# A change to a kernel

A Trainium2 kernel in raw Bass. Each change is traced through the code before it is run; then its result is given, and at the end why.

## The inputs

From the reference program:

~~~python
kernel_name = 'mk_pixart_resid_d1_seqx_r4_c5c29e'
~~~

The reference program's inputs, by name, type and shape:

~~~text
x: float32 [8, 256, 512]
ctx_2048: float32 [8, 256, 512]
itok_B_779_1933: int32 [8]
L0_ffn_gate_w: float32 [512, 8]
L0_ffn_w1: float32 [8, 512, 2048]
L0_ffn_b1: float32 [8, 2048]
L0_ffn_w2: float32 [8, 2048, 512]
L0_ffn_b2: float32 [8, 512]
L0_ffn_wd: float32 [8, 512, 32]
L0_ffn_wu: float32 [8, 32, 512]
L0_ffn_sw1: float32 [512, 2048]
L0_ffn_sb1: float32 [2048]
L0_ffn_sw2: float32 [2048, 512]
L0_ffn_sb2: float32 [512]
L0_ffn_swd: float32 [512, 32]
L0_ffn_swu: float32 [32, 512]
~~~

## The kernel

This version passes the check below. Parts that the changes do not touch are left out, as marked.

~~~python
from contextlib import ExitStack
import concourse.bass as bass
from concourse import mybir
import numpy as np
F32 = mybir.dt.float32
BF16 = mybir.dt.bfloat16
I32 = mybir.dt.int32
ALU = mybir.AluOpType
ACT = mybir.ActivationFunctionType
X_AXIS = mybir.AxisListType.X
P = 128
B, C, L = 8, 256, 512
T, D = B * C, L
HEADS, HD = 8, 32
GROUPS = T // P
GH = P // HD
QT = L // P
SCALE = 1.0 / (64 ** 0.5 * float(np.log(20)))
EPS = 1e-5
E, TOPK, RANK = 8, 2, 32
F = 4 * D
CAP = int(T * 1.25 / E)
SLOTS = TOPK * CAP
CH = SLOTS // P
KB, FB = D // P, F // P
PASS = 256
GPP = PASS // P
# ... lines 28 to 31 left out
        self.sem, self.step, self.value = sem, step, 0
    def now(self):
        return self, self.value
class Queue:
    def __init__(self):
        self.items, self.passed = [], {}
    def wait(self, *marks):
        for signal, value in marks:
            if self.passed.get(signal, 0) < value:
                self.passed[signal] = value
                self.items.append((None, signal.sem, value, None))
    def do(self, instruction, *args, done=None, **kwargs):
        self.items.append((instruction, args, kwargs, done))
        if done is not None:
            done.value += done.step
            return done.now()
    def issue(self, engine):
        for instruction, a, b, done in self.items:
# ... lines 50 to 55 left out
def build(nc, x, ctx_in, itok, gate_w, w1, b1, w2, b2, wd, wu, sw1, sb1, sw2, sb2, swd, swu, out):
    stack = ExitStack()
    with stack:
        def sb(name, shape, dt):
            return stack.enter_context(nc.sbuf_tensor(name, shape, dt))
        def signal(name, step=1):
            return Signal(stack.enter_context(nc.semaphore(name)), step)
        def dma_signal(name):
            return signal(name, 16)
        pe, act, dve, pool, sp = Queue(), Queue(), Queue(), Queue(), Queue()
        mm, tr = nc.tensor.matmul, nc.tensor.transpose
        dv, ac, gp = nc.vector, nc.scalar, nc.gpsimd
# ... lines 68 to 71 left out
        w1h, w1l = sb("w1h", [P, KB, F], BF16), sb("w1l", [P, KB, F], BF16)
        w2h, w2l = sb("w2h", [P, FB, D], BF16), sb("w2l", [P, FB, D], BF16)
# ... lines 74 to 77 left out
        hh, hl = (hidden[:, k * FB * SLOTS:(k + 1) * FB * SLOTS].rearrange("p (f n) -> p f n", n=SLOTS) for k in range(2))
        hf = [sb(f"hf{i}", [P, SLOTS], F32) for i in range(2)]
# ... lines 80 to 84 left out
        before = sb("before", [P, P], BF16)
# ... lines 86 to 88 left out
        sb1rows, sb1cols = sb("sb1rows", [FB, P], F32), sb("sb1cols", [P, FB], F32)
# ... lines 90 to 109 left out
        NX, NS = 4, 4
        xin = [at(f"xin{i}", [P, L], F32, 4) for i in range(NX)]
        cin = [at(f"cin{i}", [P, L], F32, 4) for i in range(2)]
        xn = at("xn", [P, L], F32, 4)
        routing_start = offset[0]
        QS = [at(f"QS{i}", [P, GH, L], BF16, 2) for i in range(NS)]
        KS = [at(f"KS{i}", [P, GH, L], BF16, 2) for i in range(NS)]
        VT = [at(f"VT{i}", [P, 2, QT, P], BF16, 2) for i in range(2)]
        prob = [at(f"prob{i}", [P, L], F32, 4) for i in range(3)]
        shh, shl = (hidden[:, k * FB * PASS:(k + 1) * FB * PASS].rearrange("p (f n) -> p f n", n=PASS) for k in range(2))
        NPH = 8
        spare = hidden[:, 2 * FB * PASS:2 * FB * PASS + 2 * NPH * L].rearrange("p (n l) -> p n l", l=L)
        ph = [spare[:, i, :] for i in range(NPH)]
# ... lines 123 to 126 left out
        rden = at("rden", [P, L], F32, 4)
# ... lines 128 to 130 left out
        stat = at("stat", [P, 2, 6], F32, 4)
        mv = at("mv", [P, 2, 4], F32, 4)
# ... lines 133 to 136 left out
        NST = 3
        stage = [at(f"stage{i}", [P, 2048], F32, 4) for i in range(NST)]
        xg = at("xg", [P, CH, 2 * D], BF16, 2)
        eth = [at(f"eth{i}", [P, KB, SLOTS], BF16, 2) for i in range(2)]
        etl = [at(f"etl{i}", [P, KB, SLOTS], BF16, 2) for i in range(2)]
        PB = stack.enter_context(nc.psum_tensor("banks", [P, 8, 512], F32))
        def bank(i):
            return PB[:, i, :]
        s_const = signal("s_const")
        s_pool = signal("s_pool")
        s_dve = signal("s_dve")
        s_act = signal("s_act")
        s_small = dma_signal("s_small")
        def fill(view, value):
            pool.do(gp.memset, view, value, done=s_pool)
            pool.wait(s_pool.now())
        small = []
        small.append(sp.do(nc.sync.dma_start, scale_i[:, :], itok.rearrange("(a b) -> a b", a=1).partition_broadcast(P).rearrange("p a b -> p (a b)"), done=s_small))
        small.append(sp.do(nc.sync.dma_start, gate[:, :, :], gate_w.rearrange("(k p) e -> p k e", p=P), done=s_small))
        small.append(sp.do(nc.sync.dma_start, b1rows[:, :], b1.rearrange("e (c p) -> (e c) p", p=P), done=s_small))
        small.append(sp.do(nc.sync.dma_start, sb1rows[:, :], sb1.rearrange("(c p) -> c p", p=P), done=s_small))
        small.append(sp.do(nc.sync.dma_start, b2f[0:E, :], b2, done=s_small))
        small.append(sp.do(nc.sync.dma_start, b2f[E:E + 1, :], sb2.rearrange("(a d) -> a d", a=1), done=s_small))
        loaded_small = small[-1]
        fill(ident[:, :], 0.0)
        pool.do(gp.affine_select, out=ident[:, :], in_=ident[:, :], compare_op=ALU.not_equal, fill=1.0,
                base=0, pattern=[[-1, P]], channel_multiplier=1, done=s_pool)
        pool.wait(s_pool.now())
        pool.do(gp.tensor_copy, identb[:, :], ident[:, :], done=s_const)
        fill(before[:, :], 0.0)
        pool.do(gp.affine_select, out=before[:, :], in_=before[:, :], compare_op=ALU.is_ge, fill=1.0,
# ... lines 168 to 175 left out
        for i in range(NS):
            fill(KS[i][96:P, :, :], 1.0)
        constants = s_pool.now()
        for queue in (dve, pe, act):
            queue.wait(s_const.now(), constants)
        s_scale = signal("s_scale")
        dve.wait(loaded_small)
        m = dve.do(dv.tensor_copy, scale_f[:, :], scale_i[:, :], done=s_dve)
        act.wait(m)
        m = act.do(ac.activation, scales[:, :], scale_f[:, :], ACT.Ln, done=s_act)
        dve.wait(m)
        m_scale = dve.do(dv.tensor_scalar, scales[:, :], scales[:, :], SCALE, None, ALU.mult, done=s_scale)
        act.wait(m_scale)
        def step(*args, **kwargs):
# ... lines 190 to 195 stand in the diff
        m_b2 = step(dv.tensor_tensor, b2parts[:, 2, :], b2f[:, :], b2parts[:, 1, :], ALU.subtract)
        s_bias = signal("s_bias")
        s_biasc = signal("s_biasc")
        pe.wait(loaded_small)
        pe.do(tr, bank(3)[:, 0:P], b1rows[:, :], ident[:, :])
        m = pe.do(tr, bank(3)[:, P:P + FB], sb1rows[:, :], ident[0:FB, 0:FB], done=s_bias)
        dve.wait(m)
        dve.do(dv.tensor_copy, b1cols[:, :], bank(3)[:, 0:P], done=s_biasc)
        m_biascols = dve.do(dv.tensor_copy, sb1cols[:, :], bank(3)[:, P:P + FB], done=s_biasc)
        act.wait(m_biascols)
        s_x = [dma_signal(f"s_x{i}") for i in range(NX)]
        s_c = [dma_signal(f"s_c{i}") for i in range(2)]
        s_rstd = signal("s_rstd")
        s_split = signal("s_split")
# ... lines 210 to 220 stand in the diff
        s_gate, s_logit, s_xt = signal("s_gate"), signal("s_logit"), signal("s_xt")
        x_loaded, c_loaded, split_done, khi_done, stacked, vt_done = {}, {}, {}, {}, {}, {}
# ... lines 223 to 237 stand in the diff
                sp.wait(x2_done[g - NX], x1_stored[g - NX])
            x_loaded[g] = sp.do(nc.sync.dma_start, xin[g % NX][:, :], x_rows[rows, :], done=s_x[g % NX])
            if g >= 2:
                sp.wait(split_done[g - 2], khi_done[g - 2])
            c_loaded[g] = sp.do(nc.sync.dma_start, cin[g % 2][:, :], ctx_rows[rows, :], done=s_c[g % 2])
        def prepare(g):
            s, part = g % NS, split[g % 2]
            if g >= 2:
                dve.wait(stacked[g - 2])
# ... lines 247 to 269 stand in the diff
            for k in range(2):
                for t in range(QT):
                    at_ = (k * QT + t) * P
                    pe.do(tr, view[:, at_:at_ + P], split[g % 2][:, 2 + k, t * P:t * P + P], identb[:, :],
                          done=s_vt if (k, t) == (1, QT - 1) else None)
            vt_done[g] = s_vt.now()
            act.wait(vt_done[g])
            if g >= 2:
                act.wait(pv_done[g - 2])
            bank_free[b] = act.do(ac.activation, VT[g % 2][:, :, :, :].rearrange("p a t c -> p (a t c)"), view[:, :],
                                  ACT.Copy, done=s_vtc)
            vtc_done[g] = bank_free[b]
        pv_done, vtc_done = {}, {}
        def score_max(g, i, b):
            h, t = divmod(i, QT)
            s = g % NS
            pe.wait(stacked[g], bank_free[b])
            m = pe.do(mm, bank(b), QS[s][0:96, h, t * P:t * P + P], KS[s][0:96, h, :], start=True, stop=True, done=s_S)
            dve.wait(m)
            bank_free[b] = dve.do(dv.reduce_max, rowmax[g % 2][:, i:i + 1], bank(b), X_AXIS, done=s_max)
        def max_rows(g, b):
# ... lines 291 to 295 left out
            step(dv.tensor_scalar, MS[:, :, 0], mx, -1.0, None, ALU.mult)
            m = dve.do(dv.scalar_tensor_tensor, MS[:, :, 1], mx, -1.0, MS[:, :, 0], ALU.mult, ALU.subtract, done=s_ms)
            pe.wait(m, bank_free[b])
            for t in range(QT):
                for h in range(GH):
                    last = (t, h) == (QT - 1, GH - 1)
                    pe.do(mm, bank(b)[HD * h:HD * h + HD, t * P:t * P + P], MS[:, h * QT + t, :], identb[:, :],
                          start=True, stop=True, done=s_mrow if last else None)
            mrow_done[g] = s_mrow.now()
            act.wait(mrow_done[g])
            for h in range(GH):
                act.do(ac.activation, QS[s][96:P, h, :], bank(b)[HD * h:HD * h + HD, :], ACT.Copy, done=s_mrowc)
            bank_free[b] = s_mrowc.now()
            mrowc_done[g] = bank_free[b]
        mrowc_done = {}
        tick = {"st": 0}
        ph_mark, pl_mark, ph_read = {}, {}, {}
        def exponentials(g, i, b):
            t, h = divmod(i, GH)
            s, n = g % NS, tick["st"]
            tick["st"] += 1
            pe.wait(stacked[g], mrowc_done[g], bank_free[b])
            m = pe.do(mm, bank(b), KS[s][:, h, t * P:t * P + P], QS[s][:, h, :], start=True, stop=True, done=s_ST)
            act.wait(m)
            if n >= 3:
                act.wait(ph_mark[n - 3], pl_mark[n - 3])
# ... lines 322 to 331 stand in the diff
            if i == GH * QT - 1:
                st_done[g] = s_ST.now()
# ... lines 334 to 340 stand in the diff
            opened = set()
            for k, (b, part, src) in enumerate(work):
                for h in range(GH):
                    cols = slice(HD * h, HD * h + HD)
                    lhsT = ones[:, 0:HD] if part is None else v[:, part, t, cols]
                    last = (k, h) == (len(work) - 1, GH - 1)
                    pe.do(mm, bank(b)[cols, :], lhsT, src[(n0 + h) % NPH],
                          start=t == 0 and b not in opened, stop=t == QT - 1 and k >= 3, done=s_pv if last else None)
                opened.add(b)
            for h in range(GH):
                ph_read[n0 + h] = s_pv.now()
            if t == QT - 1:
# ... lines 353 to 382 stand in the diff
            x2 = x2s[g % 2]
            pe.wait(x2_done[g], bank_free[b])
            for k in range(KB):
                pe.do(tr, bank(b)[:, k * P:k * P + P], x2[:, k * P:k * P + P], ident[:, :], done=s_x2t if k == KB - 1 else None)
            x2t_done[g] = s_x2t.now()
            act.wait(x2t_done[g])
            if g:
                act.wait(xt_ready[g - 1], gate_done[g - 1])
            m = act.do(ac.activation, x2t[:, :, :].rearrange("p k t -> p (k t)"), bank(b), ACT.Copy, done=s_x2tc)
            pe.wait(m)
            for k in range(KB):
                pe.do(mm, bank(b)[:, 0:E], x2t[:, k, :], gate[:, k, :], start=k == 0, stop=k == KB - 1,
                      done=s_gate if k == KB - 1 else None)
            gate_done[g] = s_gate.now()
            hi, lo = xth[p % 2][:, :, col:col + P], xtl[p % 2][:, :, col:col + P]
            dve.wait(m)
            if p >= 2:
                dve.wait(pass_up_done[p - 2])
            step(dv.tensor_copy, hi, x2t[:, :, :])
            xt_ready[g] = dve.do(dv.tensor_tensor, lo, x2t[:, :, :], hi, ALU.subtract, done=s_xt)
            dve.wait(gate_done[g])
# ... lines 404 to 409 stand in the diff
        gelu_mark, h_split, low_done, y_stored = {}, {}, {}, {}
        low_read = {}
        last_down = [constants]
        w1_ready, w2_ready, wd_ready, wu_ready = {}, {}, {}, {}
        def rank_features(x_hi, x_lo, halves, units):
            n = count["rank"]
            count["rank"] += 1
            b0 = units[count["up"] % len(units)]
            count["up"] += 1
            pe.wait(wd_ready["now"], *[bank_free[b0 + j] for j in range(len(halves))])
            for j, (c0, w) in enumerate(halves):
                k = 0
                for weights, data in ((wdh, x_hi), (wdh, x_lo), (wdl, x_hi)):
                    for kb in range(KB):
                        k += 1
                        pe.do(mm, bank(b0 + j)[0:WIDE, 0:w], weights[:, kb, :], data[:, kb, c0:c0 + w],
                              start=k == 1, stop=k == 3 * KB, done=s_up if (j, k) == (len(halves) - 1, 3 * KB) else None)
            act.wait(s_up.now())
            w, total = halves[0][1], sum(w for _, w in halves)
            if n:
                act.wait(low_done[n - 1])
            m = act.do(ac.activation, lowf[:, 0:total].rearrange("p (j w) -> p j w", w=w), PB[0:WIDE, b0:b0 + len(halves), 0:w],
                       ACT.Gelu, done=s_gelu)
            for j in range(len(halves)):
                bank_free[b0 + j] = m
            o = low[n % 2]
            dve.wait(m)
            if n >= 2:
                dve.wait(low_read[n - 2])
# ... lines 439 to 445 stand in the diff
            pe.wait(w1_ready["now"][fb // 4], *[bank_free[b0 + j] for j in range(len(halves))])
            f0 = fb * P
            k = 0
            for weights, data in ((w1h, x_hi), (w1h, x_lo), (w1l, x_hi)):
                for kb in range(KB):
                    k += 1
                    for j, (c0, w) in enumerate(halves):
                        pe.do(mm, bank(b0 + j)[:, 0:w], weights[:, kb, f0:f0 + P], data[:, kb, c0:c0 + w],
# ... lines 454 to 469 stand in the diff
            count["down"] += 1
            b = ybanks[n % len(ybanks)]
            cols = slice(c * P, c * P + P)
            pe.wait(bank_free[b], low_done[rank_n], wu_ready["now"])
            pe.do(mm, bank(b), low[rank_n % 2][:, cols], wus[:, :], start=True, stop=False)
            for fb in range(FB):
                pe.wait(h_split[first_up + fb], w2_ready["now"][fb // 4])
                for k, (a, w) in enumerate(((hh, w2h), (hh, w2l), (hl, w2h))):
# ... lines 478 to 485 stand in the diff
        s_stage = [dma_signal(f"s_stage{i}") for i in range(NST)]
        s_wd, s_wu = dma_signal("s_wd"), dma_signal("s_wu")
        s_rankb = dma_signal("s_rankb")
# ... lines 489 to 495 stand in the diff
            sp.wait(*stage_free.get(i, []))
# ... lines 497 to 514 stand in the diff
            dve.wait(m, written_over)
            for j in range(3):
                step(dv.tensor_copy, wdh[:, :, j * RANK:(j + 1) * RANK], wdf[:, :, :])
            for j in range(3):
                step(dv.tensor_tensor, wdl[:, :, j * RANK:(j + 1) * RANK], wdf[:, :, :], wdh[:, :, j * RANK:(j + 1) * RANK], ALU.subtract)
            stage_free["wd"] = [s_dve.now()]
            wd_ready["now"] = s_dve.now()
        def rank_up_weights(w, bias_row, written_over):
            sp.wait(written_over, m_b2, *stage_free.get("wu", []))
            for j in range(3):
                sp.do(nc.sync.dma_start, wuf[j * RANK:(j + 1) * RANK, :], w, done=s_wu)
            wu_loaded = s_wu.now()
            for j in range(3):
                sp.do(nc.sync.dma_start, wus[96 + j:97 + j, :], b2parts[bias_row:bias_row + 1, j, :], done=s_rankb)
            dve.wait(wu_loaded, written_over)
            step(dv.tensor_copy, wus[0:WIDE, :], wuf[:, :])
            m = step(dv.tensor_tensor, wus[64:96, :], wuf[64:96, :], wus[64:96, :], ALU.subtract)
            stage_free["wu"] = [m]
            dve.wait(s_rankb.now())
            wu_ready["now"] = m
            pe.wait(s_rankb.now())
# ... lines 536 to 546 stand in the diff
            yield
        added = {}
        def store_shared(p, c):
            def store(n, b):
                y = yout[n % 3]
                m = act.do(ac.activation, y[:, :], bank(b), ACT.Copy, scale=0.2, done=s_y)
                rows = slice((p * GPP + c) * P, (p * GPP + c) * P + P)
                pool.wait(m, x1_stored[p * GPP + c])
                return m, pool.do(gp.dma_start, out[rows, :], y[:, :], accum_op=ALU.add, done=s_yst[n % 3])
            return store
        FFN_BANKS = [6, 7]
        pass_state = {}
        def shared_up(p):
            hi, lo = xth[p % 2], xtl[p % 2]
            pe.wait(*[xt_ready[p * GPP + i] for i in range(GPP)])
            halves = [(0, PASS)]
            r = rank_features(hi, lo, halves, FFN_BANKS)
# ... lines 564 to 570 stand in the diff
            first, r = pass_state[p]
            for c in range(GPP):
# ... lines 573 to 608 stand in the diff
            for _ in main:
                owed += ratio
                while owed >= 1:
                    owed -= 1
                    next(other, None)
            for _ in other:
                pass
        PV_BANKS = [(4, 5), (2, 3)]
# ... lines 617 to 624 stand in the diff
            up = shared_up(p) if p >= 0 else iter(())
            down = shared_down(p) if p >= 0 else iter(())
            if p == 0:
                for _ in weights:
                    pass
            together(without_exponentials(w) if w <= LAST else iter(()), up, 17 / 16)
            together(with_exponentials(w) if w < LAST else iter(()), down, 1)
        offset[0] = routing_start
        probs = at("probs", [P, GROUPS, E], F32, 4)
        key = at("key", [P, GROUPS, E], F32, 4)
        onehot = at("onehot", [P, GROUPS, TOPK, E], F32, 4)
        onehotb = at("onehotb", [P, GROUPS, TOPK * E], BF16, 2)
        earlier = at("earlier", [P, GROUPS, TOPK * E], BF16, 2)
        chosen = at("chosen", [P, GROUPS, TOPK * E], F32, 4)
        rank_of_e = at("rank_of_e", [P, E], F32, 4)
        first_slot = at("first_slot", [P, E], F32, 4)
        red = at("red", [P, GROUPS], F32, 4)
        rsum = at("rsum", [P, GROUPS], F32, 4)
        weight = at("weight", [P, GROUPS, TOPK], F32, 4)
        place = at("place", [P, GROUPS, TOPK], F32, 4)
        place0 = at("place0", [P, GROUPS, TOPK], F32, 4)
        keep = at("keep", [P, GROUPS, TOPK], F32, 4)
        slot_of = at("slot_of", [P, GROUPS, TOPK], I32, 4)
        entry = at("entry", [P, GROUPS, TOPK, 2], I32, 4)
        empty = at("empty", [P, E * CH, 2], I32, 4)
        zrows = at("zrows", [P, 2 * D], BF16, 2)
        attention_over = [s_pv.now(), s_ST.now(), s_x2t.now(), s_logit.now(), s_xt.now(), s_out.now(),
                          s_x2r.now(), s_ph.now(), s_pl.now(), s_mrowc.now(), s_gate.now()]
        attention_over += [s.now() for s in s_x1st + s_x2st + s_stack]
        pool.wait(*attention_over)
        s_iota = signal("s_iota")
        s_fill = dma_signal("s_fill")
        pool.do(gp.iota, rank_of_e[:, :], pattern=[[-1, E]], base=E, channel_multiplier=0,
                allow_small_or_imprecise_dtypes=True, done=s_iota)
        pool.do(gp.iota, first_slot[:, :], pattern=[[SLOTS, E]], base=0, channel_multiplier=0,
                allow_small_or_imprecise_dtypes=True, done=s_iota)
        pool.do(gp.memset, empty[:, :, 1], 0, done=s_iota)
        pool.do(gp.iota, empty[:, :, 0], pattern=[[0, E * CH]], base=T, channel_multiplier=1, done=s_iota)
        for k in range(TOPK):
            pool.do(gp.iota, entry[:, :, k, 0], pattern=[[P, GROUPS]], base=0, channel_multiplier=1, done=s_iota)
        pool.do(gp.memset, zrows[:, :], 0.0, done=s_iota)
        iotas = s_iota.now()
        sp.wait(iotas)
        sp.do(nc.sync.dma_start, table.rearrange("(e p c) two -> p e (c two)", p=P, c=CH),
              empty[:, :, :].rearrange("p (e c) two -> p e (c two)", e=E), done=s_fill)
        sp.do(nc.sync.dma_start, xn_rows[T:T + P, :], zrows[:, :], done=s_fill)
        sp.do(nc.sync.dma_start, out[T:T + P, :], zrows[:, :].bitcast(F32), done=s_fill)
        filled = s_fill.now()
        def wide(ap):
            return ap.unsqueeze(2).to_broadcast([P, GROUPS, E])
        def over_groups(ap):
            return ap.unsqueeze(1).to_broadcast([P, GROUPS, E])
# ... lines 677 to 679 left out
        m = step(dv.tensor_tensor, probs[:, :, :], lg, wide(red[:, :]), ALU.subtract)
        act.wait(m)
        m = act.do(ac.activation, probs[:, :, :], probs[:, :, :], ACT.Exp, done=s_act)
        dve.wait(m)
        step(dv.tensor_reduce, rsum[:, :], probs[:, :, :], X_AXIS, ALU.add)
        step(dv.reciprocal, rsum[:, :], rsum[:, :])
# ... lines 686 to 699 left out
        pe.wait(s_dve.now(), bank_free[7])
# ... lines 701 to 708 left out
        bank_free[7] = s_dve.now()
# ... lines 710 to 717 left out
        step(dv.tensor_scalar, slot_of[:, :, 1], place[:, :, 1], float(CAP), None, ALU.add)
# ... lines 719 to 721 left out
        for g in range(GROUPS):
            for k in range(TOPK):
                pool.do(gp.indirect_dma_start, out=table, out_offset=bass.IndirectOffsetOnAxis(ap=slot_of[:, g, k:k + 1], axis=0),
                        in_=entry[:, g, k, :], in_offset=None, bounds_check=E * SLOTS - 1, oob_is_err=False, done=s_scatter)
        s_table = dma_signal("s_table")
        sp.wait(s_scatter.now())
        m_slots = sp.do(nc.sync.dma_start, slots[:, :, :, :].rearrange("p e c two -> p e (c two)"),
                        table.rearrange("(e p c) two -> p e (c two)", p=P, c=CH), done=s_table)
        s_gather = dma_signal("s_gather")
        s_et, s_etc_h, s_etc_l = signal("s_et"), signal("s_etc_h"), signal("s_etc_l")
        HALVES = [(0, CAP), (CAP, CAP)]
        E_UNITS, E_YBANKS, E_TR = [0, 2], [4, 5], [6, 7]
        attention_over += [s_up.now(), m_slots, s_dve.now()]
        rows_stored = [s.now() for s in s_x2st]
        for queue in (pe, act, dve, pool, sp):
            queue.wait(*attention_over)
        expert_x, et_read = {}, {}
        def gather(e):
# ... lines 740 to 742 left out
            for c in range(CH):
                pool.do(gp.indirect_dma_start, out=xg[:, c, :], out_offset=None, in_=xn_rows,
# ... lines 745 to 748 left out
        def transpose_slots(e):
# ... lines 750 to 753 left out
            for c in range(CH):
                b = E_TR[c % 2]
                pe.wait(bank_free[b])
                view = bank(b).bitcast(BF16)
# ... lines 758 to 760 left out
                dst = slice(c * P, c * P + P)
                src = view.rearrange("p (a k t) -> p a k t", a=2, k=KB)
                act.wait(m)
                mh = act.do(ac.activation, eth[e % 2][:, :, dst], src[:, 0], ACT.Copy, done=s_etc_h)
                act.wait(mh)
                ml = act.do(ac.activation, etl[e % 2][:, :, dst], src[:, 1], ACT.Copy, done=s_etc_l)
                bank_free[b] = ml
            et_mark[e] = s_et.now()
            expert_x[e] = [s_etc_h.now(), s_etc_l.now()]
        def store_expert(e, c):
            def store(n, b):
                y = yout[n % 3]
                act.wait(m_slots)
                m = act.do(ac.activation, y[:, :], bank(b), ACT.Copy, scale=slots[:, e, c, 1:2].bitcast(F32), done=s_y)
                pool.wait(m, filled, *[s.now() for s in s_yst])
                return m, pool.do(gp.indirect_dma_start, out=out, out_offset=bass.IndirectOffsetOnAxis(ap=slots[:, e, c, 0:1], axis=0),
                                  in_=y[:, :], in_offset=None, bounds_check=T + P - 1, oob_is_err=True, compute_op=ALU.add,
                                  done=s_yst[n % 3])
# ... lines 779 to 785 stand in the diff
            w1_ready["now"] = w1_ready["next"]
            pe.wait(*expert_x[e])
            hi, lo = eth[e % 2], etl[e % 2]
            w2_free = last_down[0]
            r = rank_features(hi, lo, HALVES, E_UNITS)
            rank_up_weights(wu[e], e, w2_free)
            if e + 1 < E:
                gather(e + 1)
            first = count["up"]
# ... lines 795 to 808 stand in the diff
                    rank_down_weights(wd[e + 1], w1_free)
                if c == 2 and e + 1 < E:
                    transpose_slots(e + 1)
            low_read[r] = last_down[0]
        sp.wait(*[s.now() for s in s_yst + s_x1st + s_x2st + [s_fill, s_scatter]])
        block = stack.enter_context(nc.Block())
        @block.sync
        def _(engine):
            sp.issue(engine)
        @block.gpsimd
        def _(engine):
            pool.issue(engine)
        @block.scalar
        def _(engine):
            act.issue(engine)
        @block.vector
        def _(engine):
            dve.issue(engine)
        @block.tensor
        def _(engine):
# ... lines 829 to 831 left out
def kernel(**inputs):
    import concourse.bacc as bacc
    from concourse.bass_utils import run_bass_kernel_spmd
    nc = bacc.Bacc("TRN2", target_bir_lowering=False, num_devices=1, dynamic_dma_scratch_size=8192)
    arrays, args = {}, []
    for name in _INPUTS:
        a = np.ascontiguousarray(inputs[name])
        arrays[f"in_{name}"] = a
        args.append(nc.dram_tensor(f"in_{name}", a.shape, mybir.dt.from_np(a.dtype), kind="ExternalInput").ap())
    out = nc.dram_tensor("out_rows", (T + P, D), F32, kind="ExternalOutput").ap()
    build(nc, *args, out)
    r = run_bass_kernel_spmd(nc, [arrays], core_ids=[0])
    return r.results[0]["out_rows"][:T].reshape(B, C, L)
~~~

## The check

Each version is built for the chip and then run in the instruction-level simulator with its race detector on. The run must end, and the outputs must be finite and agree with the reference within bounds. A version can fail by a data race, a semaphore race, a deadlock, NaN or inf, wrong values, a read of memory that it has not written, or a refusal by the build. The simulator fills memory that was never written with NaN and refuses most reads of bytes that still belong to an earlier tile.

## Change 1, to the kernel above

~~~diff
--- before.py
+++ after.py
@@ -190,6 +190,13 @@
             mark = dve.do(*args, done=s_dve, **kwargs)
             dve.wait(mark)
             return mark
+        def chain():
+            last = []
+            def link(*args, done=s_dve, **kwargs):
+                dve.wait(*last)
+                last[:] = [dve.do(*args, done=done, **kwargs)]
+                return last[0]
+            return link
         step(dv.tensor_copy, b2parts[:, 0, :], b2f[:, :])
         step(dv.tensor_tensor, b2f[:, :], b2f[:, :], b2parts[:, 0, :], ALU.subtract)
         step(dv.tensor_copy, b2parts[:, 1, :], b2f[:, :])
@@ -210,11 +217,12 @@
         s_khi = signal("s_khi")
         s_stack = [dma_signal(f"s_stack{i}") for i in range(NS)]
         s_vt, s_vtc = signal("s_vt"), signal("s_vtc")
+        s_phv = signal("s_phv")
         s_S, s_max = signal("s_S"), signal("s_max")
         s_ms, s_mrow, s_mrowc = signal("s_ms"), signal("s_mrow"), signal("s_mrowc")
         s_ST, s_exp, s_ph, s_pl, s_pv = (signal(n) for n in ("s_ST", "s_exp", "s_ph", "s_pl", "s_pv"))
         s_out = signal("s_out")
-        s_x1st = [dma_signal(f"s_x1st{i}") for i in range(2)]
+        s_x1st = [dma_signal(f"s_x1st{i}") for i in range(GROUPS)]
         s_x2, s_x2r = signal("s_x2hi"), signal("s_x2lo")
         s_x2st = [dma_signal(f"s_x2st{i}") for i in range(2)]
         s_x2t, s_x2tc = signal("s_x2t"), signal("s_x2tc")
@@ -223,15 +231,19 @@
         s_released, st_done, mrow_done, out_done, x1_stored, x2_stored = {}, {}, {}, {}, {}, {}
         xt_ready = {}
         bank_free = {i: m_biascols for i in range(8)}
-        def layer_norm(src, dst, k, src_marks):
-            dve.wait(*src_marks)
-            step(dv.bn_stats, stat[:, k, :], src)
-            step(dv.bn_aggr, mv[:, k, 0:2], stat[:, k, :])
-            m = step(dv.tensor_scalar, mv[:, k, 2:3], mv[:, k, 1:2], EPS, None, ALU.add)
+        def layer_norm(src, dst, k, link):
+            link(dv.bn_stats, stat[:, k, :], src)
+            yield
+            link(dv.bn_aggr, mv[:, k, 0:2], stat[:, k, :])
+            yield
+            m = link(dv.tensor_scalar, mv[:, k, 2:3], mv[:, k, 1:2], EPS, None, ALU.add)
             pool.wait(m)
             m = pool.do(gp.tensor_tensor, mv[:, k, 3:4], mv[:, k, 2:3], half[:, :], ALU.pow, done=s_rstd)
+            yield
+            yield
             dve.wait(m)
-            return step(dv.tensor_scalar, dst, src, mv[:, k, 0:1], mv[:, k, 3:4], ALU.subtract, ALU.mult)
+            link(dv.tensor_scalar, dst, src, mv[:, k, 0:1], mv[:, k, 3:4], ALU.subtract, ALU.mult)
+            yield
         def load_group(g):
             rows = slice(P * g, P * g + P)
             if g >= NX:
@@ -247,23 +259,31 @@
                 act.wait(stacked[g - 2])
                 act.wait(vt_done[g - 2])
                 dve.wait(vt_done[g - 2])
-            layer_norm(xin[g % NX][:, :], xn[:, :], 0, [x_loaded[g]])
-            step(dv.tensor_copy, part[:, 0, :], xn[:, :])
-            dve.do(dv.tensor_tensor, part[:, 1, :], xn[:, :], part[:, 0, :], ALU.subtract, done=s_split)
+            link = chain()
+            dve.wait(x_loaded[g])
+            if g:
+                dve.wait(split_done[g - 1])
+            yield from layer_norm(xin[g % NX][:, :], xn[:, :], 0, link)
+            link(dv.tensor_copy, part[:, 0, :], xn[:, :])
             act.wait(c_loaded[g])
             khi_done[g] = act.do(ac.activation, part[:, 2, :], cin[g % 2][:, :], ACT.Copy, done=s_khi)
+            yield
+            link(dv.tensor_tensor, part[:, 1, :], xn[:, :], part[:, 0, :], ALU.subtract, done=s_split)
+            yield
             dve.wait(khi_done[g], c_loaded[g])
             split_done[g] = dve.do(dv.tensor_tensor, part[:, 3, :], cin[g % 2][:, :], part[:, 2, :],
                                    ALU.subtract, done=s_split)
+            yield
             if g >= NS:
                 sp.wait(st_done[g - NS])
             sp.wait(split_done[g], khi_done[g])
-            for h in range(GH):
-                rows = slice(HD * h, HD * h + HD)
-                for dst, parts in ((QS[s], (0, 1, 0)), (KS[s], (2, 2, 3))):
-                    for k, which in enumerate(parts):
+            for dst, parts in ((QS[s], (0, 1, 0)), (KS[s], (2, 2, 3))):
+                for k, which in enumerate(parts):
+                    for h in range(GH):
+                        rows = slice(HD * h, HD * h + HD)
                         sp.do(nc.sync.dma_start, dst[HD * k:HD * k + HD, h, :], part[rows, which, :], done=s_stack[s])
             stacked[g] = s_stack[s].now()
+            yield
         def transpose_values(g, b):
             pe.wait(split_done[g], khi_done[g], bank_free[b])
             view = bank(b).bitcast(BF16)
@@ -322,10 +342,14 @@
             m = act.do(ac.activation, prob[n % 3][:, :], bank(b), ACT.Exp, scale=scales[:, g // 2:g // 2 + 1], done=s_exp)
             bank_free[b] = m
             if n >= NPH:
-                act.wait(ph_read[n - NPH])
+                (dve if n % 2 else act).wait(ph_read[n - NPH])
                 pool.wait(ph_read[n - NPH])
-            act.wait(m)
-            ph_mark[n] = act.do(ac.activation, ph[n % NPH], prob[n % 3][:, :], ACT.Copy, done=s_ph)
+            if n % 2:
+                dve.wait(m)
+                ph_mark[n] = dve.do(dv.tensor_copy, ph[n % NPH], prob[n % 3][:, :], done=s_phv)
+            else:
+                act.wait(m)
+                ph_mark[n] = act.do(ac.activation, ph[n % NPH], prob[n % 3][:, :], ACT.Copy, done=s_ph)
             pool.wait(ph_mark[n], m)
             pl_mark[n] = pool.do(gp.tensor_tensor, pl[n % NPH], prob[n % 3][:, :], ph[n % NPH],
                                  ALU.subtract, done=s_pl)
@@ -334,7 +358,7 @@
         def weighted_values(g, t, b_out, b_sum):
             n0 = g * GH * QT + t * GH
             v = VT[g % 2]
-            pe.wait(vtc_done[g], ph_mark[n0 + GH - 1], pl_mark[n0 + GH - 1])
+            pe.wait(vtc_done[g], ph_mark[n0 + GH - 2], ph_mark[n0 + GH - 1], pl_mark[n0 + GH - 1])
             if t == 0:
                 pe.wait(bank_free[b_out], bank_free[b_sum])
             work = [(b_sum, None, ph), (b_out, 0, ph), (b_out, 1, ph), (b_sum, None, pl), (b_out, 0, pl)]
@@ -353,30 +377,36 @@
                 pv_done[g] = s_pv.now()
         def finish_attention(g, b_out, b_sum):
             rows = slice(P * g, P * g + P)
+            link = chain()
             dve.wait(pv_done[g])
-            step(dv.reciprocal, rden[:, :], bank(b_sum))
+            if g:
+                dve.wait(out_done[g - 1])
+            for q in range(QT):
+                cols = slice(q * P, q * P + P)
+                link(dv.reciprocal, rden[:, cols], bank(b_sum)[:, cols])
+                yield
             bank_free[b_sum] = s_dve.now()
             o = xin[g % NX]
-            step(dv.tensor_tensor, rden[:, :], bank(b_out), rden[:, :], ALU.mult)
-            bank_free[b_out] = s_dve.now()
-            out_done[g] = dve.do(dv.tensor_tensor, o[:, :], o[:, :], rden[:, :], ALU.add, done=s_out)
+            bank_free[b_out] = link(dv.tensor_tensor, rden[:, :], bank(b_out), rden[:, :], ALU.mult)
+            yield
+            out_done[g] = link(dv.tensor_tensor, o[:, :], o[:, :], rden[:, :], ALU.add, done=s_out)
             sp.wait(out_done[g])
-            x1_stored[g] = sp.do(nc.sync.dma_start, out[rows, :], o[:, :], done=s_x1st[g % 2])
+            x1_stored[g] = sp.do(nc.sync.dma_start, out[rows, :], o[:, :], done=s_x1st[g])
+            yield
             x2 = x2s[g % 2]
             if g >= 2:
                 dve.wait(x2t_done[g - 2])
-            m = layer_norm(o[:, :], x2[:, :], 1, [out_done[g]])
-            x2_done[g] = m
+            yield from layer_norm(o[:, :], x2[:, :], 1, link)
+            x2_done[g] = s_dve.now()
             if g >= 2:
-                act.wait(x2_stored[g - 2])
                 dve.wait(x2_stored[g - 2])
             r = x2r[g % 2]
-            act.wait(m)
-            m = act.do(ac.activation, r[:, 0, :], x2[:, :], ACT.Copy, done=s_x2)
-            dve.wait(m)
-            m = dve.do(dv.tensor_tensor, r[:, 1, :], x2[:, :], r[:, 0, :], ALU.subtract, done=s_x2r)
+            link(dv.tensor_copy, r[:, 0, :], x2[:, :])
+            yield
+            m = link(dv.tensor_tensor, r[:, 1, :], x2[:, :], r[:, 0, :], ALU.subtract, done=s_x2r)
             sp.wait(m)
             x2_stored[g] = sp.do(nc.sync.dma_start, xn_rows[rows, :], r[:, :, :].rearrange("p a d -> p (a d)"), done=s_x2st[g % 2])
+            yield
         x2t_done, x2_done = {}, {}
         def transpose_tokens(g, b):
             p, col = g // GPP, (g % GPP) * P
@@ -404,6 +434,7 @@
             bank_free[b] = dve.do(dv.tensor_copy, logits[:, g, :], bank(b)[:, 0:E], done=s_logit)
         gate_done, pass_up_done = {}, {}
         s_up, s_gelu, s_hh, s_hl = signal("s_up"), signal("s_gelu"), signal("s_hh"), signal("s_hl")
+        s_hha, s_hlp = signal("s_hha"), signal("s_hlp")
         s_down, s_y = signal("s_down"), signal("s_y")
         s_yst = [dma_signal(f"s_yst{i}") for i in range(3)]
         count = {"up": 0, "down": 0, "rank": 0}
@@ -439,7 +470,7 @@
             step(dv.tensor_copy, o[0:WIDE, 0:total], lowf[:, 0:total])
             low_done[n] = step(dv.tensor_tensor, o[HD:2 * HD, 0:total], lowf[HD:2 * HD, 0:total], o[HD:2 * HD, 0:total], ALU.subtract)
             return n
-        def up_block(x_hi, x_lo, halves, fb, units, bias, hh, hl):
+        def up_block(x_hi, x_lo, halves, fb, units, bias, hh, hl, shared=False):
             n = count["up"]
             count["up"] += 1
             b0 = units[n % len(units)]
@@ -454,16 +485,25 @@
                               start=k == 1, stop=k == 3 * KB, done=s_up if (j, k) == (len(halves) - 1, 3 * KB) else None)
             act.wait(s_up.now())
             w, total = halves[0][1], sum(w for _, w in halves)
-            if n - 2 in h_split:
-                act.wait(h_split[n - 2])
-            m = act.do(ac.activation, hf[n % 2][:, 0:total].rearrange("p (j w) -> p j w", w=w),
+            ring = 4 if total <= SLOTS // 2 else 2
+            if n - ring in h_split:
+                act.wait(h_split[n - ring])
+            h_out = hf[n % 2][:, (n % ring) // 2 * total:][:, 0:total]
+            m = act.do(ac.activation, h_out.rearrange("p (j w) -> p j w", w=w),
                        PB[:, b0:b0 + len(halves), 0:w], ACT.Gelu, bias=bias, done=s_gelu)
             for j in range(len(halves)):
                 bank_free[b0 + j] = m
-            dve.wait(m, last_down[0])
-            dve.wait(dve.do(dv.tensor_copy, hh[:, fb, 0:total], hf[n % 2][:, 0:total], done=s_hh))
-            h_split[n] = dve.do(dv.tensor_tensor, hl[:, fb, 0:total], hf[n % 2][:, 0:total], hh[:, fb, 0:total],
-                                ALU.subtract, done=s_hl)
+            if shared:
+                act.wait(m, last_down[0])
+                m = act.do(ac.activation, hh[:, fb, 0:total], h_out, ACT.Copy, done=s_hha)
+                pool.wait(m, last_down[0])
+                h_split[n] = pool.do(gp.tensor_tensor, hl[:, fb, 0:total], h_out, hh[:, fb, 0:total],
+                                     ALU.subtract, done=s_hlp)
+            else:
+                dve.wait(m, last_down[0])
+                dve.wait(dve.do(dv.tensor_copy, hh[:, fb, 0:total], h_out, done=s_hh))
+                h_split[n] = dve.do(dv.tensor_tensor, hl[:, fb, 0:total], h_out, hh[:, fb, 0:total],
+                                    ALU.subtract, done=s_hl)
             return n
         def down_chunk(c, first_up, rank_n, ybanks, store, hh, hl):
             n = count["down"]
@@ -478,8 +518,9 @@
                     last = (fb, k) == (FB - 1, 2)
                     pe.do(mm, bank(b), a[:, fb, cols], w[:, fb, :], start=False, stop=last, done=s_down if last else None)
                 yield
-            last_down[0] = s_down.now()
-            act.wait(last_down[0])
+            last_down[0] = down = s_down.now()
+            yield
+            act.wait(down)
             if n >= 3:
                 act.wait(y_stored[n - 3])
             bank_free[b], y_stored[n] = store(n, b)
@@ -489,7 +530,7 @@
         s_whi, s_wlo = signal("s_whi"), signal("s_wlo")
         count["stage"] = 0
         stage_free = {}
-        def split_weights(stages, src, dst_hi, dst_lo, written_over):
+        def load_weights(stages, src, dst_hi, dst_lo, written_over):
             n = count["stage"]
             count["stage"] += 1
             i = n % len(stages)
@@ -497,18 +538,20 @@
             a, w = src.shape[1], src.shape[2]
             buf = stages[i].rearrange("p (a w) -> p a w", w=w)
             m = sp.do(nc.sync.dma_start, buf, src, done=s_stage[i])
-            act.wait(m, written_over)
-            hi = act.do(ac.activation, dst_hi, buf, ACT.Copy, done=s_whi)
-            dve.wait(m, hi, written_over)
-            lo = dve.do(dv.tensor_tensor, dst_lo, buf, dst_hi, ALU.subtract, done=s_wlo)
-            stage_free[i] = [hi, lo]
-            return lo
+            def split_them():
+                act.wait(m, *written_over)
+                hi = act.do(ac.activation, dst_hi, buf, ACT.Copy, done=s_whi)
+                dve.wait(m, hi, *written_over)
+                lo = dve.do(dv.tensor_tensor, dst_lo, buf, dst_hi, ALU.subtract, done=s_wlo)
+                stage_free[i] = [hi, lo]
+                return lo
+            return split_them
         def w1_quarter(stages, w, q, written_over):
             cols = slice(q * 512, q * 512 + 512)
-            return split_weights(stages, w.rearrange("(k p) f -> p k f", p=P)[:, :, cols], w1h[:, :, cols], w1l[:, :, cols], written_over)
+            return load_weights(stages, w.rearrange("(k p) f -> p k f", p=P)[:, :, cols], w1h[:, :, cols], w1l[:, :, cols], written_over)
         def w2_quarter(stages, w, q, written_over):
             rows = slice(q * 4, q * 4 + 4)
-            return split_weights(stages, w.rearrange("(k p) d -> p k d", p=P)[:, rows, :], w2h[:, rows, :], w2l[:, rows, :], written_over)
+            return load_weights(stages, w.rearrange("(k p) d -> p k d", p=P)[:, rows, :], w2h[:, rows, :], w2l[:, rows, :], written_over)
         def rank_down_weights(w, written_over):
             sp.wait(written_over, *stage_free.get("wd", []))
             m = sp.do(nc.sync.dma_start, wdf[:, :, :], w.rearrange("(k p) r -> p k r", p=P), done=s_wd)
@@ -536,11 +579,14 @@
         hstage = [hidden[:, k * FB * PASS:(k + 1) * FB * PASS].bitcast(F32) for k in range(2)]
         def shared_weights():
             w1_ready["now"], w2_ready["now"] = [], []
-            for q in range(4):
-                w1_ready["now"].append(w1_quarter(hstage, sw1, q, constants))
-                yield
-            for q in range(4):
-                w2_ready["now"].append(w2_quarter(hstage, sw2, q, constants))
+            quarters = [(w1_quarter, sw1, q, w1_ready) for q in range(4)] + [(w2_quarter, sw2, q, w2_ready) for q in range(4)]
+            loads = [f(hstage, w, q, [constants]) for f, w, q, _ in quarters[:2]]
+            yield
+            for k, quarter in enumerate(quarters):
+                quarter[3]["now"].append(loads[k]())
+                if k + 2 < len(quarters):
+                    f, w, q, _ = quarters[k + 2]
+                    loads.append(f(hstage, w, q, [constants]))
                 yield
             rank_down_weights(swd, constants)
             rank_up_weights(swu, E, constants)
@@ -564,7 +610,7 @@
             pass_state[p] = (count["up"], r)
             yield
             for fb in range(FB):
-                up_block(hi, lo, halves, fb, FFN_BANKS, sb1cols[:, fb:fb + 1], shh, shl)
+                up_block(hi, lo, halves, fb, FFN_BANKS, sb1cols[:, fb:fb + 1], shh, shl, shared=True)
                 yield
             pass_up_done[p] = s_up.now()
         def shared_down(p):
@@ -573,36 +619,47 @@
                 yield from down_chunk(c, first, r, FFN_BANKS, store_shared(p, c), shh, shl)
             low_read[r] = last_down[0]
         def without_exponentials(w):
-            if w >= 1:
-                finish_attention(2 * w - 1, *PV_BANKS[1])
-            for g in (2 * w + 2, 2 * w + 3):
-                if g < GROUPS:
-                    load_group(g)
+            side = finish_attention(2 * w - 1, *PV_BANKS[1]) if w >= 1 else iter(())
             for k, g in enumerate((2 * w, 2 * w + 1)):
                 if g < GROUPS:
-                    transpose_values(g, 3)
+                    transpose_values(g, 3 if k else 6)
                 for i in range(GH * QT):
                     if g < GROUPS:
                         score_max(g, i, i % 2)
-                    if i == 4 and w >= 1:
-                        transpose_tokens(g - 2, 2)
+                    next(side, None)
+                    if k == 0 and i == 15:
+                        for _ in side:
+                            pass
+                        for n in (2 * w + 2, 2 * w + 3):
+                            if n < GROUPS:
+                                load_group(n)
+                    if (k, i) in ((0, 4), (1, 4)) and w >= 1:
+                        transpose_tokens(g - 2, 2 if k else 7)
                     if i % 2:
                         yield
                 if g < GROUPS:
                     max_rows(g, 3)
         def with_exponentials(w):
             for k, g in enumerate((2 * w, 2 * w + 1)):
+                side = []
+                if k == 1:
+                    side.append(finish_attention(g - 1, *PV_BANKS[0]))
+                if g + 2 < GROUPS:
+                    side.append(prepare(g + 2))
                 for i in range(GH * QT):
                     exponentials(g, i, i % 2)
                     if i % GH == GH - 1 and i >= 2 * GH - 1:
                         weighted_values(g, i // GH - 1, *PV_BANKS[k])
-                    if i == 2 and k == 1:
-                        finish_attention(g - 1, *PV_BANKS[0])
-                    if i == 8 and g + 2 < GROUPS:
-                        prepare(g + 2)
-                    if i == 12:
+                    if i >= 1:
+                        for _ in range(1 + k):
+                            while side and next(side[0], "over") == "over":
+                                side.pop(0)
+                    if i % 4 == 3:
                         next(weights, None)
                     yield
+                for rest in side:
+                    for _ in rest:
+                        pass
                 weighted_values(g, QT - 1, *PV_BANKS[k])
         def together(main, other, ratio):
             owed = 0.0
@@ -617,8 +674,10 @@
         weights = shared_weights()
         load_group(0)
         load_group(1)
-        prepare(0)
-        prepare(1)
+        for g in range(2):
+            for _ in prepare(g):
+                pass
+        next(weights)
         LAST = GROUPS // 2
         for w in range(LAST + 2):
             p = w - 2
@@ -779,7 +838,20 @@
             return store
         gather(0)
         stage_free.clear()
-        w1_ready["next"] = [w1_quarter([s[:, :] for s in stage], w1[0], q, s_up.now()) for q in range(4)]
+        stages = [s[:, :] for s in stage]
+        order = [(e, f, w[e], q) for e in range(E) for f, w in ((w1_quarter, w1), (w2_quarter, w2)) for q in range(4)]
+        LEAD = NST - 1
+        pending = []
+        def next_quarter(written_over):
+            while len(pending) < len(order) and len(pending) <= quarter_at[0] + LEAD:
+                _, f, w, q = order[len(pending)]
+                pending.append(f(stages, w, q, []))
+            quarter_at[0] += 1
+            act.wait(written_over)
+            dve.wait(written_over)
+            return pending[quarter_at[0] - 1]()
+        quarter_at = [0]
+        w1_ready["next"] = [next_quarter(s_up.now()) for q in range(4)]
         rank_down_weights(wd[0], s_up.now())
         transpose_slots(0)
         for e in range(E):
@@ -795,14 +867,14 @@
             w2_ready["now"] = []
             for fb in range(FB):
                 if fb % 4 == 0:
-                    w2_ready["now"].append(w2_quarter([s[:, :] for s in stage], w2[e], fb // 4, w2_free))
+                    w2_ready["now"].append(next_quarter(w2_free))
                 up_block(hi, lo, HALVES, fb, E_UNITS, b1cols[:, e * FB + fb:e * FB + fb + 1], hh, hl)
             et_read[e] = s_up.now()
             w1_free = s_up.now()
             w1_ready["next"] = []
             for c in range(CH):
                 if c < 4 and e + 1 < E:
-                    w1_ready["next"].append(w1_quarter([s[:, :] for s in stage], w1[e + 1], c, w1_free))
+                    w1_ready["next"].append(next_quarter(w1_free))
                 for _ in down_chunk(c, first, r, E_YBANKS, store_expert(e, c), hh, hl):
                     pass
                 if c == 1 and e + 1 < E:
~~~

### Trace

1. The hunks in order.
- `chain`: DVE links on `s_dve`, each waiting on the previous link.
- New `s_phv`; `s_x1st` grows from 2 to 16.
- `layer_norm`, `prepare` and `finish_attention` become generators (`stat`, `mv`, `xn`, `rden`, `x2r`); stacking DMAs are reordered.
- `exponentials`: odd `ph` slots move to DVE; `weighted_values` waits on two `ph` marks.
- `up_block`: `hf` ring of 4; shared `hh` on ACT, `hl` on Pool (`s_hha`, `s_hlp`).
- `down_chunk`: an extra yield.
- `load_weights`: load and split separate; shared and expert prefetch.
- `without_exponentials`/`with_exponentials`: interleaving, banks 6 and 7.

2. Deadlock. Every mark comes from `do` or `now()`, so a wait names increments already queued. The combined program order satisfies all queues, and the waits cannot form a cycle. A missing dictionary key is the remaining danger, taken below.

3. `layer_norm` interleaved. `prepare` uses k=0, `finish_attention` k=1, so `stat` and `mv` rows differ. Within one, `dve.wait(*last)` orders bn_stats, bn_aggr and the EPS add; Pool waits on `m`, DVE waits on the pow. Is `xn` overwritten early? `dve.wait(split_done[g - 1])` covers its last reader, the part 1 subtraction, because `s_split` counts that one before the part 3 one. `rden` has `dve.wait(out_done[g - 1])`. `x2_done[g] = s_dve.now()` may include other links' increments, only a later point.

4. `prepare(g+2)` in round w. For w=0, g=0: needs `x_loaded[2]`, set at `k == 0 and i == 15` of `without_exponentials(0)`; `vt_done[0]` and `stacked[0]` exist. For w=6: groups 14, 15, with `st_done[10]`, `st_done[11]` set in round 5. `part[:, 2, :]` is written by ACT after its waits on `stacked[g - 2]` and `vt_done[g - 2]`. `stacked[g]` is taken after all 24 DMAs.

5. `load_group(2w+3)` waits on `x2_done[2w-1]` and `x1_stored[2w-1]`. At i==15 `for _ in side` drains `finish_attention(2w-1)` first, so both keys exist. That generator has 13 yields and 16 steps are offered. `xin` is safe.

6. Banks. In `without_exponentials`, side reads banks 2 and 3 during k=0. Main uses 0/1, bank 6 (`transpose_values`), bank 7 (`transpose_tokens`), and bank 3 only in `max_rows`, after the drain. Bank 2 is touched at k=1. `shared_up` also uses 6 and 7, but each `up_block`, `transpose_values` and `transpose_tokens` call queues its reader and sets `bank_free` before returning, and the next PE user waits on it. `down_chunk` is split by yields on 6/7, but runs beside `with_exponentials`, which uses 0, 1, 2, 3, 4, 5. With k=1, `finish_attention(2w)` reads 4/5 while PV writes 2/3. No conflict.

7. Token order. `transpose_tokens(2w-2)` at (0,4) uses `x2_done` from the previous round's drained side; 2w-1 at (1,4) comes after the drain. `finish_attention(g)` needs `x2t_done[g-2]`: for 2w-1 it is 2w-3, from round w-1. Present.

8. `ph` on two engines. n0 is a multiple of 4, so n0+2 is on `s_ph`, n0+3 on `s_phv`; both are waited for by PE, and earlier ones have lower counts. Slot reuse: the writing engine waits on `ph_read[n - NPH]`, Pool too. `prob[n%3]` reuse waits on `ph_mark[n-3]` and `pl_mark[n-3]`. `s_phv` is absent from `attention_over`, yet `s_pv` follows those writes.

9. `up_block`. CAP=320, SLOTS=640. Shared total 256 ≤ 320 gives ring 4; the last column is 512 ≤ 640. Expert total 640 gives ring 2 at offset 0. Do rank calls, which also advance `count["up"]`, leave a hole? For block 21, n-4=17 is a rank call; the slot's last user is 13, and ACT already waited on `h_split[14..16]` of the same semaphore. The first expert block has n-2 = the last shared block, so it waits on the newest `s_hlp`. This closes.

10. Shared `hh`, `hl`: ACT and Pool wait on `last_down[0]`; Pool waits on the ACT copy; PE waits on Pool's `h_split`. Pool reads SBUF only, and a mixed F32/BF16 subtract is the same form as `pl`.

11. `shh`/`shl` alias `hstage`. Formerly DVE wrote them, after its own `lo` reads; now ACT and Pool do. Is DVE's read of quarters 6 and 7 ordered? `rank_down_weights` is queued on DVE after those reads, and its `s_dve` mark is `wd_ready["now"]`, on which `rank_features` holds PE before the first block. The Trainium skill describes VectorE as strict FIFO. So a later operation's completion follows the read; ACT's Gelu follows PE, and Pool follows ACT. ACT's `hi` read precedes on its own queue, and DVE's `lo` also waited on it.

12. Shared loads: loads 0 and 1 go up front; load k+2 is issued after split k, with `stage_free[i]` set. `ph` starts past 2·FB·PASS, outside `hstage`. At w=2 any remaining weights would be drained before `shared_up(0)`.

13. Expert loads: the first call issues indices 0, 1, 2; call q issues q+2 into the stage of q-1, whose split was already queued and is waited on through `stage_free`. Stage numbering starts at n=8 (stage 2), still modulo 3. The order w1[e], w2[e], w1[e+1] matches the calls; 64 entries. `written_over` is waited for on ACT and DVE before each split. `s_stage[i]` rises again only after its former wait passed.

14. `down_chunk`: `down` is captured before the yield, so the store waits on its own matmuls; `together` drains the generator before the next `shared_up`.

15. `x2r` moved to DVE: it keeps `dve.wait(x2_stored[g - 2])`; the removed ACT wait guarded ACT's write. Sixteen `s_x1st` semaphores plus three more bring the printed total to roughly 90, below the 256 on the core, of which some are reserved.

16. No fault was found. The riskiest access is ACT/Pool writing `shh`/`shl` over the staging bytes DVE last read; `pe.wait(wd_ready["now"], ...)` closes it through DVE's order. Lines left out could hold an alias not visible here. The forecast is a pass.

Verdict before the run: it passes the check (chance of passing: 80 in 100).

### Result

The version passed the check.

## Why change 1 passed

A near version failed with a semaphore race:

~~~text
SemaphoreRace: Pool (I-2199) waits for semaphore $136 s_x1st1 >= 112, which can be met by SP (I-687) (incremented it to 112) and also by SP (I-695) (incremented it to 128): on hardware the wait may pass after either.
~~~

From that version to this one:

~~~diff
--- before.py
+++ after.py
@@ -223,5 +223,5 @@
         s_ST, s_exp, s_ph, s_pl, s_pv = (signal(n) for n in ("s_ST", "s_exp", "s_ph", "s_pl", "s_pv"))
         s_out = signal("s_out")
-        s_x1st = [dma_signal(f"s_x1st{i}") for i in range(2)]
+        s_x1st = [dma_signal(f"s_x1st{i}") for i in range(GROUPS)]
         s_x2, s_x2r = signal("s_x2hi"), signal("s_x2lo")
         s_x2st = [dma_signal(f"s_x2st{i}") for i in range(2)]
@@ -392,5 +392,5 @@
             out_done[g] = link(dv.tensor_tensor, o[:, :], o[:, :], rden[:, :], ALU.add, done=s_out)
             sp.wait(out_done[g])
-            x1_stored[g] = sp.do(nc.sync.dma_start, out[rows, :], o[:, :], done=s_x1st[g % 2])
+            x1_stored[g] = sp.do(nc.sync.dma_start, out[rows, :], o[:, :], done=s_x1st[g])
             yield
             x2 = x2s[g % 2]
~~~

The place most easily broken is the wait `pool.wait(m, x1_stored[p * GPP + c])` before the accumulating DMA onto the same rows of `out`. The line that keeps it right is `s_x1st = [dma_signal(f"s_x1st{i}") for i in range(GROUPS)]`, with `done=s_x1st[g]`. Each of the 16 semaphores then receives one increment, so a wait for 16 has one possible source.

The near version used `s_x1st[g % 2]`. On `s_x1st1`, 112 is 7 × 16, the store of group 13, and 128 is that of group 15. Pool waits for 112 in pass 6, which runs beside round 8, the round where group 15 is finished. Earlier odd stores are held apart by `sp.wait(x2_done[g - NX], x1_stored[g - NX])`; for group 13 that would need a load of group 17, and only 16 exist. SP therefore issues group 15's store without having seen group 13's complete, nothing orders that store after Pool's wait, and either can meet the wait.

The rule comes from the message. The Trainium skill's DMA page gives the same hazard: increments of two DMAs in flight can fill one count before the first has landed.

The passing kernel before the change also had two semaphores and no such SP wait; what protected it is not traced here. Its un-interleaved `finish_attention`, and so its order of waits, may be the reason, but no run shown here tests that.

On a chip. No chip run of this version is shown, and a pass in the simulator leaves that open.

The trace in hindsight. No step examined the deciding line for ambiguity. Step 15 treated the 16 semaphores only as a count against 256, and steps 2 and 5 checked that marks exist, not which increment could meet them. The pass was thus forecast without closing the main risk.

Step 6's "bank 3 only in `max_rows`" holds at k=0 only: `transpose_values(g, 3 if k else 6)` also uses bank 3 at k=1. That use follows the drain at `k == 0 and i == 15`, so its conclusion about banks 2 and 3 stands.

The result settles, for the simulator, the staging alias of step 11 and the ring of step 9. Step 16 leaves aliases in left-out lines open.

To carry over. When interleaving lets several DMA stores be outstanding, check for each wait for a partial count on a shared DMA semaphore that the next DMA on it is issued only after the earlier one's completion was observed, or is ordered after that wait, including the last groups, where a load's wait no longer exists; otherwise the wait may be ambiguous, and giving each store its own semaphore cures that.
